# A change to a kernel

A Trainium2 kernel in raw Bass. Each change is traced through the code before it is run; then its result is given, and at the end why.

## The inputs

The reference program's inputs, by name, type and shape:

~~~text
L0_attn_hidden_states: float32 [8, 512, 128]
L0_attn_Wq: float32 [128, 128]
L0_attn_Wk: float32 [128, 128]
L0_attn_Wv: float32 [128, 128]
L0_attn_Wo: float32 [128, 128]
L0_ffn_gate_w: float32 [8, 128]
L0_ffn_expert_bias: float32 [8]
L0_ffn_w_up: float32 [8, 176, 128]
L0_ffn_w_down: float32 [8, 128, 176]
L0_ffn_shared_w_up: float32 [176, 128]
L0_ffn_shared_w_down: float32 [128, 176]
~~~

## The kernel

This version passes the check below.

~~~python
from contextlib import ExitStack
import numpy as np
import concourse.bass as bass
from concourse import mybir
F32 = mybir.dt.float32
BF16 = mybir.dt.bfloat16
U32 = mybir.dt.uint32
ALU = mybir.AluOpType
ACT = mybir.ActivationFunctionType
AX = mybir.AxisListType
P = 128
BATCH, SEQ, DIM = 8, 512, 128
HEADS = 16
HEAD = DIM // HEADS
CHUNKS = SEQ // P
GROUP = 4
GROUPS = HEADS // GROUP
EXPERTS, HID = 8, 176
TAIL = HID - P
TAIL_ROWS = 64
PAIRS = EXPERTS // 2
EPS = 1e-5
PARTS = 3
Q_PART = [0, 1, 2, 0, 1, 0]
K_PART = [0, 0, 0, 1, 1, 2]
SCORE_ROWS = HEAD * len(Q_PART)
MAX_ROWS = 96
NEG_ROW = 96
EXP_ROWS = NEG_ROW + PARTS
LEAD = 7
VCOLS = 32
STACKS = 2 * len(Q_PART)
SCALE = float(HEAD) ** 0.5
(UT1, OT, Y, X1T, GATE, SH_TAIL, SH_MAIN, XE0, XE1, XE2, UP0, UP1, UPT0, XE3, UP2, UP3, UPT1,
 UP4, UP5, UPT2, UP6, UP7, UPT3, DOWN) = range(24)
POST_USES = 25
XE_USE = [XE0, XE1, XE2, XE3]
UP_USE = [(UP0, UP1, UPT0), (UP2, UP3, UPT1), (UP4, UP5, UPT2), (UP6, UP7, UPT3)]
AUX_FIRST, AUX_USES = 6, 9
AUX_PROJ = [0, 1, 2, 4, 5]
AUX_NEGMAX = {1: 3, 2: 6, 3: 7}
def build_layer(nc, x, x_t, rope, consts, w_qkv, w_o, gate_w, bias, up_main, up_tail, down_main, down_tail,
                sh_up, sh_down, out):
    with ExitStack() as ctx:
        def sb(name, shape, dt=F32):
            return ctx.enter_context(nc.sbuf_tensor(name, shape, dt))
        def psum(name, shape, dt=F32):
            return ctx.enter_context(nc.psum_tensor(name, shape, dt))
        def sem(name):
            return ctx.enter_context(nc.semaphore(name))
        exp_ps = psum("exp_ps", [P, 2, SEQ])
        max_ps = psum("max_ps", [P, 2, SEQ])
        pv_ps = psum("pv_ps", [P, SEQ])
        aux_ps = psum("aux_ps", [P, SEQ])
        post_ps = psum("post_ps", [P, 2, SEQ])
        aux_bf = aux_ps[:, :].bitcast(BF16)
        q_op = sb("q_op", [P, HEADS, SEQ], BF16)
        k_op = sb("k_op", [P, HEADS, SEQ], BF16)
        v_op = sb("v_op", [P, 2, CHUNKS * HEADS, VCOLS])
        probs = sb("probs", [P, 2, GROUP, CHUNKS, SEQ])
        xt = sb("xt", [P, SEQ])
        xtok = sb("xtok", [P, CHUNKS, DIM])
        cos_sin = sb("cos_sin", [P, 2, SEQ])
        turned = sb("turned", [P, 2, 2, SEQ])
        roped = turned[:, :, 0, :]
        remain = turned[:, :, 1, :]
        part = sb("part", [P, 2, PARTS, SEQ], BF16)
        ident = sb("ident", [P, P])
        ident_bf = sb("ident_bf", [P, P], BF16)
        eid = sb("eid", [P, CHUNKS, EXPERTS])
        bias_sb = sb("bias_sb", [P, CHUNKS, EXPERTS])
        half_neg = sb("half_neg", [P, CHUNKS])
        negmax = sb("negmax", [P, 2, CHUNKS, GROUP])
        negrem = sb("negrem", [P, 2, CHUNKS, GROUP])
        negpart = sb("negpart", [P, 2, CHUNKS, GROUP, PARTS], BF16)
        negrow = sb("negrow", [2 * PARTS * 2, 2, SEQ], BF16)
        u_sb = sb("u_sb", [P, 2, SEQ])
        recip = sb("recip", [P, 2, CHUNKS * GROUP, 2])
        o_sb = sb("o_sb", [P, CHUNKS, DIM])
        ot_sb = sb("ot_sb", [P, SEQ])
        res = sb("res", [P, 2, CHUNKS, DIM])
        stats = sb("stats", [P, 2, CHUNKS, 6])
        mv = sb("mv", [P, 2, CHUNKS, 2])
        veps = sb("veps", [P, 2, CHUNKS])
        rstd = sb("rstd", [P, 2, CHUNKS])
        x1 = sb("x1", [P, CHUNKS, DIM])
        x1t = sb("x1t", [P, SEQ])
        y_out = sb("y_out", [P, CHUNKS, DIM])
        carrier = sb("carrier", [P, 1])
        gexp = sb("gexp", [P, CHUNKS, EXPERTS])
        gden = sb("gden", [P, CHUNKS, EXPERTS])
        score = sb("score", [P, CHUNKS, EXPERTS])
        biased = sb("biased", [P, CHUNKS, EXPERTS])
        top = sb("top", [P, CHUNKS, 8])
        top_id = sb("top_id", [P, CHUNKS, 8], U32)
        pick = sb("pick", [P, 2, CHUNKS, EXPERTS])
        picked = sb("picked", [P, CHUNKS, EXPERTS])
        gated = sb("gated", [P, CHUNKS, EXPERTS])
        xe = sb("xe", [P, 2, 2, CHUNKS, DIM], BF16)
        xet = sb("xet", [P, EXPERTS, SEQ], BF16)
        relu_bf = sb("relu_bf", [P, 2, 3, SEQ], BF16)
        hid = sb("hid", [P, PAIRS, 3, SEQ], BF16)
        stage = hid[:, :, :, :].rearrange("p a k s -> p (a k s)").bitcast(F32)
        upm_f = stage[:, 0:EXPERTS * P].rearrange("p (e n) -> p e n", e=EXPERTS)
        upt_f = stage[:, 1024:1024 + EXPERTS * TAIL_ROWS].rearrange("p (e n) -> p e n", e=EXPERTS)
        dnm_f = stage[:, 1536:1536 + EXPERTS * DIM].rearrange("p (e n) -> p e n", e=EXPERTS)
        dnt_f = stage[:, 2560:2560 + PAIRS * DIM].rearrange("p (e n) -> p e n", e=PAIRS)
        sh_relu = sb("sh_relu", [P, 2, SEQ])
        sh_hid = sh_relu
        wqkv_sb = sb("wqkv_sb", [P, 5, DIM])
        wo_sb = sb("wo_sb", [P, DIM])
        gate_sb = sb("gate_sb", [P, EXPERTS])
        upm = sb("upm", [P, EXPERTS, P], BF16)
        upt = sb("upt", [P, EXPERTS, TAIL_ROWS], BF16)
        dnm = sb("dnm", [P, EXPERTS, DIM], BF16)
        dnt = sb("dnt", [P, PAIRS, DIM], BF16)
        shup_sb = sb("shup_sb", [P, P + TAIL_ROWS])
        shdn_sb = sb("shdn_sb", [P, 3, DIM])
        qkv_w_loaded = sem("qkv_w_loaded")
        post_w_loaded = sem("post_w_loaded")
        weights_cast = sem("weights_cast")
        ones_set = sem("ones_set")
        ident_cast = sem("ident_cast")
        xt_loaded = sem("xt_loaded")
        xtok_loaded = sem("xtok_loaded")
        proj_filled = sem("proj_filled")
        negrow_filled = sem("negrow_filled")
        aux_drained = sem("aux_drained")
        rope_done = sem("rope_done")
        part0_done = sem("part0_done")
        remain_done = sem("remain_done")
        part1_done = sem("part1_done")
        part2_done = sem("part2_done")
        stacked = sem("stacked")
        placed = [sem(f"placed{g}") for g in range(GROUPS)]
        max_filled = sem("max_filled")
        max_taken = sem("max_taken")
        negsplit = sem("negsplit")
        negmax_placed = [sem("negmax_placed0"), sem("negmax_placed1")]
        exp_filled = sem("exp_filled")
        probs_ready = sem("probs_ready")
        pv_done = sem("pv_done")
        u_ready = sem("u_ready")
        post_filled = sem("post_filled")
        post_drained = [sem("post_drained0"), sem("post_drained1")]
        recip_done = sem("recip_done")
        o_ready = sem("o_ready")
        stats_done = [sem("stats1_done"), sem("stats2_done")]
        aggr_done = [sem("aggr1_done"), sem("aggr2_done")]
        norm_step = [sem("norm1_step"), sem("norm2_step")]
        route_step = sem("route_step")
        gated_ready = sem("gated_ready")
        xe_ready = sem("xe_ready")
        hid_ready = sem("hid_ready")
        sh_ready = sem("sh_ready")
        stored = sem("stored")
        ROUTE_STEPS = 7
        def at_least(eng, s, value):
            if isinstance(value, int) and value <= 0:
                return
            eng.wait_ge(s, value)
        def aux_proj(b, first, k):
            return k if first else AUX_USES * b + (AUX_FIRST - AUX_USES + AUX_PROJ[k])
        def aux_negmax(b, g, last):
            if g == 0:
                return AUX_USES * b + (AUX_FIRST - 1)
            return AUX_USES * b + (AUX_FIRST + (g - 1 if last else AUX_NEGMAX[g]))
        def post_full(c, n):
            return POST_USES * c + (n + 2)
        def wait_post_bank(eng, c, n):
            at_least(eng, post_drained[n % 2], (13 * c + (n // 2 + 1)) if n % 2 == 0 else (12 * c + n // 2))
        def wait_post_drained(eng, c, n):
            eng.wait_ge(post_drained[n % 2], (13 * c + (n // 2 + 2)) if n % 2 == 0 else (12 * c + (n // 2 + 1)))
        stack_dram = nc.dram_tensor("stack_dram", (2, 2, HEADS, SCORE_ROWS, SEQ), BF16, kind="Internal").ap()
        x_v = x.rearrange("(b c p) d -> b p c d", b=BATCH, p=P)
        out_v = out.rearrange("(b c p) d -> b p c d", b=BATCH, p=P)
        xt_v = x_t.rearrange("d (b s) -> b d s", b=BATCH)
        block = ctx.enter_context(nc.Block())
        @block.sync
        def _(sp):
            def load_xt(b, first):
                if not first:
                    sp.wait_ge(proj_filled, 5 * b)
                sp.dma_start(xt[:, :], xt_v[b]).then_inc(xt_loaded, 16)
            def load_xtok(c):
                at_least(sp, stats_done[0], 4 * c)
                sp.dma_start(xtok[:, :, :], x_v[c]).then_inc(xtok_loaded, 16)
            def stack_part(b, par, which, n):
                sp.wait_ge((part0_done, part1_done, part2_done)[n], 2 * b + which + 1)
                for slot, part_of in enumerate((Q_PART, K_PART)[which]):
                    if part_of == n:
                        dst = stack_dram[par, which, :, HEAD * slot:HEAD * slot + HEAD, :]
                        sp.dma_start(dst, part[:, which, n, :]).then_inc(stacked, 16)
            def stack_q_k(b, par):
                if not isinstance(b, int) or b >= 2:
                    sp.wait_ge(placed[GROUPS - 1], 32 * (b - 1))
                for which, n in ((0, 0), (0, 1), (1, 0), (0, 2), (1, 1), (1, 2)):
                    stack_part(b, par, which, n)
            def place(b, par, g):
                if g == 0:
                    sp.wait_ge(stacked, 16 * STACKS * (b + 1))
                at_least(sp, exp_filled, 64 * (b - 1) + 16 * (g + 1))
                heads = slice(GROUP * g, GROUP * g + GROUP)
                for which, op in enumerate((q_op, k_op)):
                    sp.dma_start(op[0:SCORE_ROWS, heads, :], stack_dram[par, which, heads].rearrange("h r s -> r h s"))\
                      .then_inc(placed[g], 16)
            def place_negmax(b, g, last=False):
                sp.wait_ge(aux_drained, aux_negmax(b, g, last) + 1)
                for j in range(GROUP):
                    sp.dma_start(q_op[NEG_ROW:NEG_ROW + PARTS, GROUP * g + j, :],
                                 negrow[PARTS * j:PARTS * j + PARTS, g % 2, :]).then_inc(negmax_placed[g % 2], 16)
            def iteration(b, par, first, last):
                if not last:
                    load_xt(b + 1, False)
                if not first:
                    load_xtok(b - 1)
                    place(b, par, 3)
                place_negmax(b, 1, last)
                if not last:
                    stack_q_k(b + 1, 1 - par)
                place_negmax(b, 2, last)
                if not last:
                    place(b + 1, 1 - par, 0)
                    place(b + 1, 1 - par, 1)
                place_negmax(b, 3, last)
                if not last:
                    place(b + 1, 1 - par, 2)
                    place_negmax(b + 1, 0)
            load_xt(0, True)
            sp.dma_start(wqkv_sb[:, :, :], w_qkv.rearrange("j d o -> d j o")).then_inc(qkv_w_loaded, 16)
            sp.dma_start(cos_sin[:, :, :], rope.rearrange("j d s -> d j s")).then_inc(qkv_w_loaded, 16)
            sp.dma_start(ident[:, :], consts[:, 0:P]).then_inc(qkv_w_loaded, 16)
            sp.dma_start(eid[:, :, :], consts[:, P:P + CHUNKS * EXPERTS].rearrange("p (c e) -> p c e", c=CHUNKS))\
              .then_inc(qkv_w_loaded, 16)
            sp.wait_ge(ones_set, 7)
            stack_q_k(0, 0)
            for g in range(GROUPS):
                place(0, 0, g)
            place_negmax(0, 0)
            for dst, src in ((wo_sb[:, :], w_o), (gate_sb[:, :], gate_w), (bias_sb[:, :, :], bias),
                             (upm_f[:, :, :], up_main), (upt_f[:, :, :], up_tail), (dnm_f[:, :, :], down_main),
                             (dnt_f[0:TAIL, :, :], down_tail[:, 0]),
                             (dnt_f[TAIL_ROWS:TAIL_ROWS + TAIL, :, :], down_tail[:, 1]),
                             (shup_sb[:, :], sh_up), (shdn_sb[:, 0, :], sh_down[0:P, :]),
                             (shdn_sb[0:TAIL, 1, :], sh_down[P:HID, :]),
                             (shdn_sb[TAIL_ROWS:TAIL_ROWS + TAIL, 2, :], sh_down[P:HID, :])):
                sp.dma_start(dst, src).then_inc(post_w_loaded, 16)
            iteration(0, 0, True, False)
            with sp.Fori(1, BATCH - 2, 2) as i:
                for u in range(2):
                    iteration(i + u, (1 + u) % 2, False, False)
            iteration(BATCH - 1, (BATCH - 1) % 2, False, True)
            load_xtok(BATCH - 1)
        @block.tensor
        def _(pe):
            mm = nc.tensor.matmul
            def project(b, first, k):
                if k == 0:
                    pe.wait_ge(xt_loaded, 16 * b + 16)
                    if first:
                        pe.wait_ge(qkv_w_loaded, 64)
                at_least(pe, aux_drained, aux_proj(b, first, k))
                if k < 4:
                    mm(aux_ps[:, :], wqkv_sb[:, k, :], xt[:, :], start=True, stop=True).then_inc(proj_filled, 1)
                    return
                for c in range(CHUNKS):
                    last = mm(aux_ps[:, P * c:P * c + P], xt[:, P * c:P * c + P], wqkv_sb[:, 4, :],
                              start=True, stop=True)
                last.then_inc(proj_filled, 1)
            def max_scores(b, h, c):
                if h % GROUP == 0 and c == 0:
                    pe.wait_ge(placed[h // GROUP], 32 * b + 32)
                at_least(pe, max_taken, 64 * b + (4 * h + c - 1))
                mm(max_ps[:, c % 2, :], q_op[0:MAX_ROWS, h, P * c:P * c + P], k_op[0:MAX_ROWS, h, :],
                   start=True, stop=True).then_inc(max_filled, 1)
            def exp_scores(b, h, c):
                if h % GROUP == 0 and c == 0:
                    g = h // GROUP
                    pe.wait_ge(negmax_placed[g % 2], 128 * b + 64 * (g // 2 + 1))
                at_least(pe, probs_ready, 64 * b + (4 * h + c - 1))
                mm(exp_ps[:, c % 2, :], k_op[0:EXP_ROWS, h, P * c:P * c + P], q_op[0:EXP_ROWS, h, :],
                   start=True, stop=True).then_inc(exp_filled, 1)
            def negmax_rows(b, g, last=False):
                pe.wait_ge(negsplit, 16 * b + 4 * (g + 1))
                pe.wait_ge(aux_drained, aux_negmax(b, g, last))
                for c in range(CHUNKS):
                    t = nc.tensor.transpose(aux_bf[0:12, P * c:P * c + P],
                                            negpart[:, g % 2, c].rearrange("p j n -> p (j n)"), ident_bf[:, :])
                t.then_inc(negrow_filled, 1)
            def values(b, par, g, c, half):
                if g < 0:
                    par = 1 - par
                if g == 0 and c == 0 and half == 0:
                    pe.wait_ge(aux_drained, v_drained[0])
                opens, closes = g % 2 == 0 and c == 0, g % 2 == 1 and c == CHUNKS - 1
                if (opens and half == 1) or (closes and half == 0):
                    return
                if half == 0 or closes:
                    pe.wait_ge(probs_ready, 64 * b + (16 * g + 13 + c))
                    if g >= 0 and opens:
                        at_least(pe, u_ready, 2 * b + g // 2)
                cols = slice(0, SEQ) if opens or closes else slice(SEQ // 2 * half, SEQ // 2 * (half + 1))
                for j in range(GROUP):
                    h = GROUP * (g % GROUPS) + j
                    m = mm(pv_ps[VCOLS * j:VCOLS * j + VCOLS, cols], v_op[:, par, HEADS * c + h, :],
                           probs[:, g % 2, j, c, cols], start=opens, stop=closes)
                if half == 1 or opens:
                    m.then_inc(pv_done, 1)
            def transposes(dst, src, filled):
                for c in range(CHUNKS):
                    t = nc.tensor.transpose(dst[:, P * c:P * c + P], src(c), ident[:, :])
                t.then_inc(filled, 1)
            def u_half0(b):
                pe.wait_ge(u_ready, 2 * b + 1)
                at_least(pe, post_drained[0], 13 * b)
                transposes(post_ps[:, 0, :], lambda c: u_sb[:, 0, P * c:P * c + P], post_filled)
            def down(c, tokens, pairs):
                bank = post_ps[:, DOWN % 2, :]
                if pairs[0] == 0 and tokens[0] == 0:
                    wait_post_bank(pe, c, DOWN)
                    pe.wait_ge(sh_ready, 2 * c + 2)
                    mm(bank, q_op[64:MAX_ROWS, 0, 0:P], q_op[64:MAX_ROWS, 0, :], start=True, stop=False)
                if tokens[0] == 0:
                    pe.wait_ge(hid_ready, 4 * c + (pairs[-1] + 1))
                for k in tokens:
                    dst, tok = bank[:, P * k:P * k + P], slice(P * k, P * k + P)
                    if pairs[0] == 0:
                        half, col = k // 2, P * (k % 2)
                        mm(dst, sh_hid[:, 0, tok], shdn_sb[:, 0, :], start=False, stop=False)
                        mm(dst, sh_hid[:, 1, col:col + P], shdn_sb[:, 1 + half, :], start=False, stop=False)
                    for pair in pairs:
                        for e in range(2):
                            mm(dst, hid[:, pair, e, tok], dnm[:, 2 * pair + e, :], start=False, stop=False)
                        m = mm(dst, hid[:, pair, 2, tok], dnt[:, pair, :], start=False, stop=(pair == PAIRS - 1 and k == CHUNKS - 1))
                if pairs[-1] == PAIRS - 1:
                    m.then_inc(post_filled, 1)
            def post(c, n):
                wait_post_bank(pe, c, n)
                bank = post_ps[:, n % 2, :]
                if n == UT1:
                    pe.wait_ge(u_ready, 2 * c + 2)
                    transposes(bank, lambda k: u_sb[:, 1, P * k:P * k + P], post_filled)
                elif n == OT:
                    wait_post_drained(pe, c, UT1)
                    transposes(bank, lambda k: o_sb[:, k, :], post_filled)
                elif n == Y:
                    wait_post_drained(pe, c, OT)
                    for k in range(CHUNKS):
                        m = mm(bank[:, P * k:P * k + P], ot_sb[:, P * k:P * k + P], wo_sb[:, :], start=True, stop=True)
                    m.then_inc(post_filled, 1)
                elif n == X1T:
                    pe.wait_ge(norm_step[0], 4 * c + 4)
                    transposes(bank, lambda k: x1[:, k, :], post_filled)
                elif n == GATE:
                    wait_post_drained(pe, c, X1T)
                    for k in range(CHUNKS):
                        m = mm(bank[:, EXPERTS * k:EXPERTS * k + EXPERTS], x1t[:, P * k:P * k + P], gate_sb[:, :],
                               start=True, stop=True)
                    m.then_inc(post_filled, 1)
                elif n == SH_MAIN:
                    mm(bank, shup_sb[:, 0:P], x1t[:, :], start=True, stop=True).then_inc(post_filled, 1)
                elif n == SH_TAIL:
                    for half in range(2):
                        row = TAIL_ROWS * half
                        m = mm(bank[row:row + TAIL_ROWS, 0:SEQ // 2], shup_sb[:, P:P + TAIL_ROWS],
                               x1t[:, SEQ // 2 * half:SEQ // 2 * (half + 1)], start=True, stop=True)
                    m.then_inc(post_filled, 1)
                elif n in XE_USE:
                    pair = XE_USE.index(n)
                    pe.wait_ge(xe_ready, 8 * c + 2 * pair + 2)
                    bank_bf = bank.bitcast(BF16)
                    for e in range(2):
                        for k in range(CHUNKS):
                            t = nc.tensor.transpose(bank_bf[:, SEQ * e + P * k:SEQ * e + P * k + P],
                                                    xe[:, pair % 2, e, k, :], ident_bf[:, :])
                    t.then_inc(post_filled, 1)
                else:
                    pair = [n in uses for uses in UP_USE].index(True)
                    kind = UP_USE[pair].index(n)
                    wait_post_drained(pe, c, XE_USE[pair])
                    if kind < 2:
                        e = 2 * pair + kind
                        mm(bank, upm[:, e, :], xet[:, e, :], start=True, stop=True).then_inc(post_filled, 1)
                    else:
                        for half in range(2):
                            e = 2 * pair + half
                            r = TAIL_ROWS * half
                            m = mm(bank[r:r + TAIL_ROWS, :], upt[:, e, :], xet[:, e, :], start=True, stop=True)
                        m.then_inc(post_filled, 1)
            def misc(b, at, first, last):
                if not last and at in PROJ_AT:
                    project(b + 1, False, PROJ_AT[at])
                if at in NEGMAX_AT:
                    g = NEGMAX_AT[at]
                    if g:
                        negmax_rows(b, g, last)
                    elif not last:
                        negmax_rows(b + 1, 0)
                if not first:
                    for n in POST_AT.get(at, ()):
                        post(b - 1, n)
                    if at in DOWN_AT:
                        down(b - 1, *DOWN_AT[at])
                if at == (15, 3):
                    u_half0(b)
            v_drained = [0]
            def iteration(b, par, first, last):
                v_drained[0] = aux_proj(b, first, 4) + 1
                for s in range(HEADS):
                    for c in range(CHUNKS):
                        hm = s + LEAD
                        exp_scores(b, s, c)
                        if hm < HEADS:
                            max_scores(b, hm, c)
                        elif not last:
                            max_scores(b + 1, hm - HEADS, c)
                        if c % 2 == 0 and (s >= GROUP or (s < 3 and not first)):
                            values(b, par, s // GROUP - 1, s % GROUP, c // 2)
                        if s == 2 and c % 2 == 1 and not first:
                            values(b, par, -1, 3, c // 2)
                        misc(b, (s, c), first, last)
            for k in range(5):
                project(0, True, k)
            for h in range(LEAD):
                for c in range(CHUNKS):
                    max_scores(0, h, c)
                if h == GROUP:
                    pe.wait_ge(ident_cast, 1)
                    negmax_rows(0, 0)
            pe.wait_ge(ones_set, 7)
            iteration(0, 0, True, False)
            pe.wait_ge(weights_cast, 4)
            pe.wait_ge(post_w_loaded, 16 * 12)
            with pe.Fori(1, BATCH - 2, 2) as i:
                for u in range(2):
                    iteration(i + u, (1 + u) % 2, False, False)
            iteration(BATCH - 1, (BATCH - 1) % 2, False, True)
            for c in range(CHUNKS):
                for half in range(2):
                    values(BATCH, BATCH % 2, -1, c, half)
            for n in range(DOWN):
                post(BATCH - 1, n)
                if n == UP7:
                    down(BATCH - 1, range(CHUNKS), (0, 1, 2))
            down(BATCH - 1, range(CHUNKS), (3,))
        @block.scalar
        def _(act):
            def probabilities(b, s, c):
                act.wait_ge(exp_filled, 64 * b + (4 * s + c + 1))
                g = s // GROUP
                if s % GROUP == 0:
                    at_least(act, pv_done, 16 * b + (4 * (g - 2) + c + 1))
                nc.scalar.activation(probs[:, g % 2, s % GROUP, c, :], exp_ps[:, c % 2, :], ACT.Exp,
                                     scale=SCALE).then_inc(probs_ready, 1)
            def take_v(b, par, first):
                act.wait_ge(proj_filled, 5 * b + 5)
                if first:
                    act.wait_ge(ones_set, 7)
                at_least(act, pv_done, 16 * (b - 1))
                src = aux_ps[:, :].rearrange("p (a w j d) -> p w a j d", w=2, j=GROUP, d=HEAD)
                dst = v_op[:, par, :, :].rearrange("p (a w j) n -> p w a j n", w=2, j=GROUP)
                for w in range(2):
                    off = (HEAD + 1) * w
                    m = nc.scalar.activation(dst[:, w, :, :, off:off + HEAD], src[:, w], ACT.Copy)
                m.then_inc(aux_drained, 1)
            def take_negmax_rows(b, g):
                act.wait_ge(negrow_filled, 4 * b + g + 1)
                at_least(act, negmax_placed[g % 2], 128 * b + 64 * (g // 2))
                nc.scalar.activation(negrow[:, g % 2, :], aux_bf[0:12, 0:SEQ], ACT.Copy).then_inc(aux_drained, 1)
            def first_part(b, which):
                act.wait_ge(rope_done, 2 * b + which + 1)
                at_least(act, stacked, 16 * STACKS * b)
                nc.scalar.activation(part[:, which, 0, :], roped[:, which, :], ACT.Copy).then_inc(part0_done, 1)
            def second_part(b, which):
                act.wait_ge(remain_done, 2 * b + which + 1)
                nc.scalar.activation(part[:, which, 1, :], remain[:, which, :], ACT.Copy).then_inc(part1_done, 1)
            def take_u(b, half):
                act.wait_ge(pv_done, 16 * b + 8 * (half + 1))
                at_least(act, post_filled, POST_USES * (b - 1) + 1 if half == 0 else POST_USES * b)
                nc.scalar.activation(u_sb[:, half, :], pv_ps[:, :], ACT.Copy).then_inc(u_ready, 1)
            def post(c, n):
                act.wait_ge(post_filled, post_full(c, n))
                bank = post_ps[:, n % 2, :]
                done = post_drained[n % 2]
                if n == OT:
                    nc.scalar.activation(ot_sb[:, :], bank, ACT.Copy).then_inc(done, 1)
                elif n == X1T:
                    nc.scalar.activation(x1t[:, :], bank, ACT.Copy).then_inc(done, 1)
                elif n == GATE:
                    at_least(act, route_step, ROUTE_STEPS * c)
                    nc.scalar.activation(gexp[:, :, :].rearrange("p c e -> p (c e)"), bank[:, 0:CHUNKS * EXPERTS],
                                         ACT.Exp, scale=-1.0).then_inc(done, 1)
                elif n == SH_MAIN:
                    nc.scalar.activation(sh_relu[:, 0, :], bank, ACT.Relu).then_inc(done, 1)
                elif n == SH_TAIL:
                    nc.scalar.activation(sh_relu[:, 1, 0:SEQ // 2], bank[:, 0:SEQ // 2], ACT.Relu).then_inc(done, 1)
                elif n in XE_USE:
                    pair = XE_USE.index(n)
                    nc.scalar.activation(xet[:, 2 * pair:2 * pair + 2, :].rearrange("p e s -> p (e s)"),
                                         bank.bitcast(BF16), ACT.Copy).then_inc(done, 1)
                else:
                    pair = [n in uses for uses in UP_USE].index(True)
                    kind = UP_USE[pair].index(n)
                    if kind == 0:
                        at_least(act, hid_ready, 4 * c + max(pair - 1, 0))
                    nc.scalar.activation(relu_bf[:, pair % 2, kind, :], bank, ACT.Relu).then_inc(done, 1)
            def square_shared(c):
                wait_post_drained(act, c, SH_TAIL)
                wait_post_drained(act, c, SH_MAIN)
                nc.scalar.activation(sh_hid[:, 0, :], sh_relu[:, 0, :], ACT.Square).then_inc(sh_ready, 1)
                nc.scalar.activation(sh_hid[:, 1, 0:SEQ // 2], sh_relu[:, 1, 0:SEQ // 2], ACT.Square).then_inc(sh_ready, 1)
            def misc(b, par, at, first, last):
                if at == TAKE_U_AT[0]:
                    take_u(b, 0)
                if at == TAKE_U_AT[1] and not first:
                    take_u(b - 1, 1)
                if not last:
                    if PROJ_AT.get(at) == 4:
                        take_v(b + 1, 1 - par, False)
                    if at in FIRST_PART_AT:
                        first_part(b + 1, FIRST_PART_AT.index(at))
                    if at in SECOND_PART_AT:
                        second_part(b + 1, SECOND_PART_AT.index(at))
                if at in NEGMAX_AT:
                    g = NEGMAX_AT[at]
                    if g:
                        take_negmax_rows(b, g)
                    elif not last:
                        take_negmax_rows(b + 1, 0)
                if not first:
                    for n in POST_AT.get(at, ()):
                        if n in ACT_POST:
                            post(b - 1, n)
                    if at == SHARED_AT:
                        square_shared(b - 1)
            def iteration(b, par, first, last):
                for s in range(HEADS):
                    for c in range(CHUNKS):
                        probabilities(b, s, c)
                        misc(b, par, (s, c), first, last)
            first_part(0, 0)
            second_part(0, 0)
            first_part(0, 1)
            second_part(0, 1)
            take_v(0, 0, True)
            take_negmax_rows(0, 0)
            iteration(0, 0, True, False)
            with act.Fori(1, BATCH - 2, 2) as i:
                for u in range(2):
                    iteration(i + u, (1 + u) % 2, False, False)
            iteration(BATCH - 1, (BATCH - 1) % 2, False, True)
            take_u(BATCH - 1, 1)
            for n in range(POST_USES - 1):
                if n in ACT_POST:
                    post(BATCH - 1, n)
                if n == SH_MAIN:
                    square_shared(BATCH - 1)
        @block.vector
        def _(dve):
            def wait_alone(s, value):
                dve.wait_ge(s, value)
                nc.vector.memset(carrier[:, :], 0.0)
            def row_max(b, h, c):
                dve.wait_ge(max_filled, 64 * b + (4 * h + c + 1))
                j = h % GROUP
                nc.vector.tensor_reduce(negmax[:, (h // GROUP) % 2, c, j:j + 1], max_ps[:, c % 2, :],
                                        AX.X, ALU.max, negate=True).then_inc(max_taken, 1)
            def split_negmax(b, g, k):
                w = g % 2
                m, r = negmax[:, w], negrem[:, w]
                dst = [negpart[:, w, :, :, n] for n in range(PARTS)]
                if k == 0:
                    dve.wait_ge(max_taken, 64 * b + 16 * (g + 1))
                    at_least(dve, negrow_filled, 4 * b + (g - 1))
                    nc.vector.tensor_copy(dst[0], m).then_inc(negsplit, 1)
                    return
                dve.wait_ge(negsplit, 16 * b + 4 * g + k)
                if k == 1:
                    nc.vector.tensor_tensor(r, m, dst[0], ALU.subtract).then_inc(negsplit, 1)
                elif k == 2:
                    nc.vector.tensor_copy(dst[1], r).then_inc(negsplit, 1)
                else:
                    nc.vector.tensor_tensor(dst[2], r, dst[1], ALU.subtract).then_inc(negsplit, 1)
            def turn(b, k):
                dve.wait_ge(proj_filled, 5 * b + k + 1)
                at_least(dve, part2_done, 2 * b)
                nc.vector.tensor_tensor(turned[:, k // 2, k % 2, :], aux_ps[:, :], cos_sin[:, k % 2, :],
                                        ALU.mult).then_inc(aux_drained, 1)
            def denominators(c, half):
                dve.wait_ge(post_filled, POST_USES * c + (2 if half else 1))
                v = post_ps[:, 0, :].rearrange("p (a n) -> p a n", n=VCOLS)
                nc.vector.reciprocal(recip[:, half], v[:, :, HEAD:2 * HEAD + 2:HEAD + 1]).then_inc(recip_done, 1)
            def normalise_o(c, half):
                v = post_ps[:, 0, :].rearrange("p (a n) -> p a n", n=VCOLS)
                dve.wait_ge(recip_done, 2 * c + half + 1)
                at_least(dve, post_filled, POST_USES * c)
                for w in range(2):
                    lo = (HEAD + 1) * w
                    src = v[:, :, lo:lo + HEAD].rearrange("p (k j) d -> p k j d", j=GROUP)
                    r = recip[:, half, :, w:w + 1].rearrange("p (k j) o -> p k j o", j=GROUP)
                    first_head = HEAD * (2 * GROUP * half + GROUP * w)
                    dst = o_sb[:, :, first_head:first_head + GROUP * HEAD].rearrange("p k (j d) -> p k j d", j=GROUP)
                    m = nc.vector.tensor_tensor(dst, src, r.to_broadcast([P, CHUNKS, GROUP, HEAD]), ALU.mult)
                m.then_inc(post_drained[0], 1)
            def residual(c, which, n):
                dve.wait_ge(post_filled, post_full(c, n))
                at_least(dve, norm_step[which], 4 * c)
                if which == 0:
                    dve.wait_ge(xtok_loaded, 16 * c + 16)
                other = (xtok, x1)[which]
                nc.vector.tensor_tensor(res[:, which].rearrange("p c d -> p (c d)"), post_ps[:, n % 2, :],
                                        other[:, :, :].rearrange("p c d -> p (c d)"), ALU.add)\
                  .then_inc(post_drained[n % 2], 1)
            def statistics(c, which, n):
                wait_post_drained(dve, c, n)
                for k in range(CHUNKS):
                    nc.vector.bn_stats(stats[:, which, k, :], res[:, which, k, :]).then_inc(stats_done[which], 1)
            def mean_and_variance(c, which):
                wait_alone(stats_done[which], 4 * c + 4)
                for k in range(CHUNKS):
                    nc.vector.bn_aggr(mv[:, which, k, :], stats[:, which, k, :]).then_inc(aggr_done[which], 1)
            def route(c, k):
                base = ROUTE_STEPS * c
                if k == 0:
                    wait_post_drained(dve, c, GATE)
                    nc.vector.tensor_scalar(gden[:, :, :], gexp[:, :, :], 1.0, None, ALU.add).then_inc(route_step, 1)
                elif k == 1:
                    dve.wait_ge(route_step, base + 1)
                    nc.vector.reciprocal(score[:, :, :], gden[:, :, :]).then_inc(route_step, 1)
                elif k == 2:
                    dve.wait_ge(route_step, base + 2)
                    nc.vector.tensor_tensor(biased[:, :, :], score[:, :, :], bias_sb[:, :, :], ALU.add)\
                      .then_inc(route_step, 1)
                elif k == 3:
                    wait_alone(route_step, base + 3)
                    for chunk in range(CHUNKS):
                        m = nc.vector.max(top[:, chunk, :], biased[:, chunk, :])
                    m.then_inc(route_step, 1)
                elif k == 4:
                    wait_alone(route_step, base + 4)
                    for chunk in range(CHUNKS):
                        m = nc.vector.max_index(top_id[:, chunk, :], top[:, chunk, :], biased[:, chunk, :])
                    m.then_inc(route_step, 1)
                elif k == 5:
                    dve.wait_ge(route_step, base + 5)
                    for w in range(2):
                        m = nc.vector.tensor_tensor(pick[:, w], eid[:, :, :],
                                                    top_id[:, :, w:w + 1].to_broadcast([P, CHUNKS, EXPERTS]),
                                                    ALU.is_equal)
                    m.then_inc(route_step, 1)
                elif k == 6:
                    dve.wait_ge(route_step, base + 6)
                    nc.vector.tensor_tensor(picked[:, :, :], pick[:, 0], pick[:, 1], ALU.add).then_inc(route_step, 1)
                else:
                    dve.wait_ge(route_step, base + 7)
                    at_least(dve, xe_ready, 8 * c)
                    nc.vector.tensor_tensor(gated[:, :, :], picked[:, :, :], score[:, :, :], ALU.mult)\
                      .then_inc(gated_ready, 1)
            def take_xet(c, n):
                dve.wait_ge(post_filled, post_full(c, n))
                pair = XE_USE.index(n)
                nc.vector.tensor_copy(xet[:, 2 * pair:2 * pair + 2, :].rearrange("p e s -> p (e s)"),
                                      post_ps[:, n % 2, :].bitcast(BF16)).then_inc(post_drained[n % 2], 1)
            def square_hidden(c, pair):
                for n in UP_USE[pair][1:]:
                    wait_post_drained(dve, c, n)
                src = relu_bf[:, pair % 2].rearrange("p k s -> p (k s)")
                nc.vector.tensor_tensor(hid[:, pair].rearrange("p k s -> p (k s)"), src, src, ALU.mult)\
                  .then_inc(hid_ready, 1)
            def misc(b, at, first, last):
                s, c = at
                if not last and PROJ_AT.get(at, 4) < 4:
                    turn(b + 1, PROJ_AT[at])
                k = CHUNKS * (s % GROUP) + c - (CHUNKS - 1)
                g = (s - s % GROUP + LEAD) // GROUP
                if 0 <= k < 4:
                    if g < GROUPS:
                        split_negmax(b, g, k)
                    elif not last:
                        split_negmax(b + 1, 0, k)
                if not first:
                    if at == UT1_AT[0]:
                        denominators(b - 1, 1)
                    elif at == UT1_AT[1]:
                        normalise_o(b - 1, 1)
                    for which, n in enumerate((Y, DOWN)):
                        if at == RESIDUAL_AT[which]:
                            residual(b - 1, which, n)
                        if at == STATS_AT[which]:
                            statistics(b - 1, which, n)
                        if which == 0 and at == AGGR_AT:
                            mean_and_variance(b - 1, 0)
                    for n in POST_AT.get(at, ()):
                        if n in DVE_POST:
                            take_xet(b - 1, n)
                    for k in ROUTE_AT.get(at, ()):
                        route(b - 1, k)
                    if at in SQUARE_AT:
                        square_hidden(b - 1, SQUARE_AT.index(at))
                if at == (15, 3):
                    denominators(b, 0)
                    if not first:
                        mean_and_variance(b - 1, 1)
                    normalise_o(b, 0)
            def iteration(b, first, last):
                for s in range(HEADS):
                    for c in range(CHUNKS):
                        hm = s + LEAD
                        if hm < HEADS:
                            row_max(b, hm, c)
                        elif not last:
                            row_max(b + 1, hm - HEADS, c)
                        misc(b, (s, c), first, last)
            dve.wait_ge(qkv_w_loaded, 64)
            nc.vector.tensor_copy(ident_bf[:, :], ident[:, :]).then_inc(ident_cast, 1)
            for k in range(4):
                turn(0, k)
            for h in range(LEAD):
                for c in range(CHUNKS):
                    row_max(0, h, c)
                if h == GROUP - 1:
                    for k in range(4):
                        split_negmax(0, 0, k)
            iteration(0, True, False)
            dve.wait_ge(post_w_loaded, 16 * 12)
            with dve.Fori(1, BATCH - 2, 2) as i:
                for u in range(2):
                    iteration(i + u, False, False)
            iteration(BATCH - 1, False, True)
            for n in range(DOWN + 1):
                if n == UT1:
                    denominators(BATCH - 1, 1)
                    normalise_o(BATCH - 1, 1)
                if n in (Y, DOWN):
                    which = (Y, DOWN).index(n)
                    residual(BATCH - 1, which, n)
                    statistics(BATCH - 1, which, n)
                    mean_and_variance(BATCH - 1, which)
                if n in DVE_POST:
                    take_xet(BATCH - 1, n)
                if n == GATE:
                    for k in range(ROUTE_STEPS + 1):
                        route(BATCH - 1, k)
                for pair in range(PAIRS):
                    if n == UP_USE[pair][2]:
                        square_hidden(BATCH - 1, pair)
        @block.gpsimd
        def _(pool):
            def rope_sum(b, which):
                pool.wait_ge(aux_drained, rope_ready[which])
                nc.gpsimd.tensor_tensor(roped[:, which, :], turned[:, which, 0, :], turned[:, which, 1, :], ALU.add)\
                  .then_inc(rope_done, 1)
            def remainder(b, which):
                pool.wait_ge(part0_done, 2 * b + which + 1)
                pool.wait_ge(rope_done, 2 * b + which + 1)
                nc.gpsimd.tensor_tensor(remain[:, which, :], roped[:, which, :], part[:, which, 0, :], ALU.subtract)\
                  .then_inc(remain_done, 1)
            def third_part(b, which):
                pool.wait_ge(part1_done, 2 * b + which + 1)
                pool.wait_ge(remain_done, 2 * b + which + 1)
                nc.gpsimd.tensor_tensor(part[:, which, 2, :], remain[:, which, :], part[:, which, 1, :], ALU.subtract)\
                  .then_inc(part2_done, 1)
            rope_ready = [0, 0]
            def split_q_k(b, first):
                for which in range(2):
                    rope_ready[which] = aux_proj(b, first, 2 * which + 1) + 1
                rope_sum(b, 0)
                remainder(b, 0)
                rope_sum(b, 1)
                third_part(b, 0)
                remainder(b, 1)
                third_part(b, 1)
            def normalise(c, which):
                step, base = norm_step[which], 4 * c
                pool.wait_ge(aggr_done[which], 4 * c + 4)
                nc.gpsimd.tensor_tensor(res[:, which], res[:, which],
                                        mv[:, which, :, 0:1].to_broadcast([P, CHUNKS, DIM]), ALU.subtract)\
                  .then_inc(step, 1)
                nc.gpsimd.tensor_scalar(veps[:, which, :], mv[:, which, :, 1], EPS, 1.0, ALU.add, ALU.mult)\
                  .then_inc(step, 1)
                pool.wait_ge(step, base + 2)
                nc.gpsimd.tensor_tensor(rstd[:, which, :], veps[:, which, :], half_neg[:, :], ALU.pow).then_inc(step, 1)
                pool.wait_ge(step, base + 3)
                if which == 0:
                    at_least(pool, post_filled, POST_USES * c)
                    at_least(pool, stats_done[1], 4 * c)
                else:
                    at_least(pool, stored, 16 * c)
                nc.gpsimd.tensor_tensor((x1, y_out)[which][:, :, :], res[:, which],
                                        rstd[:, which, :].unsqueeze(2).to_broadcast([P, CHUNKS, DIM]), ALU.mult)\
                  .then_inc(step, 1)
            def scale_tokens(c):
                pool.wait_ge(gated_ready, c + 1)
                pool.wait_ge(norm_step[0], 4 * c + 4)
                for e in range(EXPERTS):
                    pair = e // 2
                    if e % 2 == 0:
                        at_least(pool, post_filled,
                                 post_full(c, XE_USE[pair - 2]) if pair >= 2 else POST_USES * c)
                    nc.gpsimd.tensor_tensor(xe[:, pair % 2, e % 2], x1[:, :, :],
                                            gated[:, :, e:e + 1].to_broadcast([P, CHUNKS, DIM]), ALU.mult)\
                      .then_inc(xe_ready, 1)
            def finish(c):
                normalise(c, 1)
                pool.wait_ge(norm_step[1], 4 * c + 4)
                pool.dma_start(out_v[c], y_out[:, :, :]).then_inc(stored, 16)
            def iteration(b, first, last):
                if not last:
                    split_q_k(b + 1, False)
                if not first:
                    normalise(b - 1, 0)
                    scale_tokens(b - 1)
                    finish(b - 1)
            nc.gpsimd.memset(k_op[:, :, :], 1.0).then_inc(ones_set, 1)
            nc.gpsimd.memset(q_op[:, :, :], 0.0).then_inc(ones_set, 1)
            nc.gpsimd.memset(v_op[:, :, :, :], 0.0).then_inc(ones_set, 1)
            nc.gpsimd.memset(dnt_f[:, :, :], 0.0).then_inc(ones_set, 1)
            nc.gpsimd.memset(half_neg[:, :], -0.5).then_inc(ones_set, 1)
            nc.gpsimd.memset(shdn_sb[:, 1:3, :], 0.0).then_inc(ones_set, 1)
            pool.wait_ge(ones_set, 3)
            v = v_op[:, :, :, :].rearrange("p t (a w j) n -> p t w a j n", w=2, j=GROUP)
            for t in range(2):
                for w in range(2):
                    col = HEAD + (HEAD + 1) * w
                    m = nc.gpsimd.memset(v[:, t, w, :, :, col:col + 1], 1.0)
            m.then_inc(ones_set, 1)
            split_q_k(0, True)
            pool.wait_ge(post_w_loaded, 16 * 12)
            for dst, src in ((upm, upm_f), (upt, upt_f), (dnm, dnm_f), (dnt, dnt_f)):
                nc.gpsimd.tensor_copy(dst[:, :, :], src[:, :, :]).then_inc(weights_cast, 1)
            iteration(0, True, False)
            with pool.Fori(1, BATCH - 2, 2) as i:
                for u in range(2):
                    iteration(i + u, False, False)
            iteration(BATCH - 1, False, True)
            normalise(BATCH - 1, 0)
            scale_tokens(BATCH - 1)
            finish(BATCH - 1)
            pool.wait_ge(stored, 16 * BATCH)
PROJ_AT = {(0, 1): 0, (0, 3): 1, (1, 1): 2, (2, 1): 3, (3, 3): 4}
FIRST_PART_AT = ((2, 0), (3, 0))
SECOND_PART_AT = ((2, 3), (4, 0))
NEGMAX_AT = {(1, 3): 1, (5, 3): 2, (9, 3): 3, (13, 3): 0}
TAKE_U_AT = ((11, 1), (2, 3))
UT1_AT = ((3, 1), (3, 2))
POST_AT = {(3, 1): (UT1,), (4, 1): (OT,), (4, 3): (Y,), (6, 3): (X1T,), (7, 1): (GATE,), (7, 3): (SH_TAIL,),
           (8, 1): (SH_MAIN,), (9, 3): (XE0,), (10, 1): (XE1,), (10, 3): (XE2,), (11, 1): (UP0, UP1),
           (11, 3): (UPT0, XE3), (12, 1): (UP2, UP3), (12, 3): (UPT1, UP4), (13, 1): (UP5, UPT2),
           (13, 3): (UP6, UP7), (14, 1): (UPT3,)}
DOWN_AT = {(14, 3): (range(0, 2), (0, 1, 2)), (15, 1): (range(2, 4), (0, 1, 2)), (15, 3): (range(0, 4), (3,))}
RESIDUAL_AT = ((4, 3), (15, 3))
STATS_AT = ((5, 0), (15, 3))
AGGR_AT = (5, 1)
ROUTE_AT = {(7, 2): (0, 1), (7, 3): (2,), (8, 0): (3,), (8, 1): (4,), (8, 2): (5,), (8, 3): (6, 7)}
SHARED_AT = (9, 0)
SQUARE_AT = ((12, 0), (13, 0), (13, 2), (14, 2))
DVE_POST = (XE1, XE3)
ACT_POST = (OT, X1T, GATE, SH_TAIL, SH_MAIN, XE0, XE2) + sum(UP_USE, ())
def shape_constants():
    f = np.float32
    base = f(10000.0 * (SEQ / 256.0) ** (HEAD / (HEAD - 2)))
    inv_freq = (f(1.0) / base ** (np.arange(0, HEAD, 2, dtype=f) / f(HEAD))).astype(f)
    angle = np.arange(SEQ, dtype=f)[None, :] * np.tile(inv_freq, 2 * HEADS)[:, None]
    sign = np.tile(np.repeat(np.array([-1.0, 1.0], f), HEAD // 2), HEADS)[:, None]
    rope = np.stack([np.cos(angle), sign * np.sin(angle)]).astype(f)
    numbers = np.tile(np.arange(EXPERTS, dtype=f), (P, CHUNKS))
    return rope, np.concatenate([np.eye(P, dtype=f), numbers], axis=1)
def kernel(**inputs):
    import concourse.bacc as bacc
    from concourse.bass_utils import run_bass_kernel_spmd
    g = {k.removeprefix("L0_"): np.asarray(v) for k, v in inputs.items()}
    x = g["attn_hidden_states"].reshape(BATCH * SEQ, DIM)
    turn = np.concatenate([np.arange(1, HEAD, 2), np.arange(0, HEAD, 2)])
    rotated = (HEAD * np.arange(HEADS)[:, None] + turn[None, :]).reshape(-1)
    wq, wk, wv = (g[f"attn_W{n}"] for n in "qkv")
    up, down = g["ffn_w_up"], g["ffn_w_down"]
    up_t = up.transpose(2, 0, 1)
    down_t = down.transpose(0, 2, 1)
    rope, consts = shape_constants()
    arrays = {
        "x": x,
        "x_t": x.T,
        "rope": rope,
        "consts": consts,
        "w_qkv": np.stack([wq.T, wq[rotated].T, wk.T, wk[rotated].T, wv.T]),
        "w_o": g["attn_Wo"].T,
        "gate_w": g["ffn_gate_w"].T,
        "bias": np.broadcast_to(g["ffn_expert_bias"], (P, CHUNKS, EXPERTS)),
        "up_main": up_t[:, :, :P],
        "up_tail": np.pad(up_t[:, :, P:], ((0, 0), (0, 0), (0, TAIL_ROWS - TAIL))),
        "down_main": down_t[:, :P].transpose(1, 0, 2),
        "down_tail": down_t[:, P:].reshape(PAIRS, 2, TAIL, DIM).transpose(2, 1, 0, 3),
        "sh_up": np.pad(g["ffn_shared_w_up"].T, ((0, 0), (0, TAIL_ROWS - TAIL))),
        "sh_down": g["ffn_shared_w_down"].T,
    }
    nc = bacc.Bacc("TRN2", target_bir_lowering=False, num_devices=1)
    args, sent = {}, {}
    for name, a in arrays.items():
        a = np.ascontiguousarray(a)
        sent[f"in_{name}"] = a
        args[name] = nc.dram_tensor(f"in_{name}", a.shape, mybir.dt.from_np(a.dtype), kind="ExternalInput").ap()
    out = nc.dram_tensor("out_y", (BATCH * SEQ, DIM), F32, kind="ExternalOutput").ap()
    build_layer(nc, out=out, **args)
    r = run_bass_kernel_spmd(nc, [sent], core_ids=[0])
    return r.results[0]["out_y"].reshape(BATCH, SEQ, DIM)
~~~

## The check

Each version is built for the chip and then run in the instruction-level simulator with its race detector on. The run must end, and the outputs must be finite and agree with the reference within bounds. A version can fail by a data race, a semaphore race, a deadlock, NaN or inf, wrong values, a read of memory that it has not written, or a refusal by the build. The simulator fills memory that was never written with NaN and refuses most reads of bytes that still belong to an earlier tile.

## Change 1, to the kernel above

~~~diff
--- before.py
+++ after.py
@@ -37,8 +37,8 @@
 XE_USE = [XE0, XE1, XE2, XE3]
 UP_USE = [(UP0, UP1, UPT0), (UP2, UP3, UPT1), (UP4, UP5, UPT2), (UP6, UP7, UPT3)]
 AUX_FIRST, AUX_USES = 6, 9
-AUX_PROJ = [0, 1, 2, 4, 5]
-AUX_NEGMAX = {1: 3, 2: 6, 3: 7}
+AUX_PROJ = [0, 1, 2, 3, 5]
+AUX_NEGMAX = {1: 4, 2: 6, 3: 7}
 def build_layer(nc, x, x_t, rope, consts, w_qkv, w_o, gate_w, bias, up_main, up_tail, down_main, down_tail,
                 sh_up, sh_down, out):
     with ExitStack() as ctx:
@@ -681,7 +681,7 @@
                 if not first:
                     if at == UT1_AT[0]:
                         denominators(b - 1, 1)
-                    elif at == UT1_AT[1]:
+                    if at == UT1_AT[1]:
                         normalise_o(b - 1, 1)
                     for which, n in enumerate((Y, DOWN)):
                         if at == RESIDUAL_AT[which]:
@@ -837,23 +837,24 @@
             scale_tokens(BATCH - 1)
             finish(BATCH - 1)
             pool.wait_ge(stored, 16 * BATCH)
-PROJ_AT = {(0, 1): 0, (0, 3): 1, (1, 1): 2, (2, 1): 3, (3, 3): 4}
-FIRST_PART_AT = ((2, 0), (3, 0))
-SECOND_PART_AT = ((2, 3), (4, 0))
-NEGMAX_AT = {(1, 3): 1, (5, 3): 2, (9, 3): 3, (13, 3): 0}
-TAKE_U_AT = ((11, 1), (2, 3))
-UT1_AT = ((3, 1), (3, 2))
-POST_AT = {(3, 1): (UT1,), (4, 1): (OT,), (4, 3): (Y,), (6, 3): (X1T,), (7, 1): (GATE,), (7, 3): (SH_TAIL,),
-           (8, 1): (SH_MAIN,), (9, 3): (XE0,), (10, 1): (XE1,), (10, 3): (XE2,), (11, 1): (UP0, UP1),
-           (11, 3): (UPT0, XE3), (12, 1): (UP2, UP3), (12, 3): (UPT1, UP4), (13, 1): (UP5, UPT2),
-           (13, 3): (UP6, UP7), (14, 1): (UPT3,)}
-DOWN_AT = {(14, 3): (range(0, 2), (0, 1, 2)), (15, 1): (range(2, 4), (0, 1, 2)), (15, 3): (range(0, 4), (3,))}
-RESIDUAL_AT = ((4, 3), (15, 3))
-STATS_AT = ((5, 0), (15, 3))
-AGGR_AT = (5, 1)
-ROUTE_AT = {(7, 2): (0, 1), (7, 3): (2,), (8, 0): (3,), (8, 1): (4,), (8, 2): (5,), (8, 3): (6, 7)}
+PROJ_AT = {(0, 1): 0, (0, 3): 1, (1, 1): 2, (1, 3): 3, (4, 3): 4}
+FIRST_PART_AT = ((1, 3), (2, 3))
+SECOND_PART_AT = ((2, 2), (3, 2))
+NEGMAX_AT = {(2, 1): 1, (6, 1): 2, (10, 1): 3, (14, 1): 0}
+TAKE_U_AT = ((11, 2), (2, 3))
+UT1_AT = ((3, 1), (3, 1))
+POST_AT = {(3, 1): (UT1,), (3, 3): (OT,), (4, 1): (Y,), (6, 2): (X1T,), (7, 0): (GATE,), (7, 1): (SH_TAIL,),
+           (8, 1): (SH_MAIN,), (9, 1): (XE0,), (9, 3): (XE1,), (10, 3): (XE2, UP0), (11, 0): (UP1,),
+           (11, 1): (UPT0,), (11, 3): (XE3, UP2), (12, 1): (UP3,), (12, 2): (UPT1,), (12, 3): (UP4, UP5),
+           (13, 1): (UPT2, UP6), (13, 3): (UP7, UPT3)}
+DOWN_AT = {(14, 0): (range(0, 1), (0, 1, 2)), (14, 3): (range(1, 3), (0, 1, 2)),
+           (15, 1): (range(3, 4), (0, 1, 2)), (15, 3): (range(0, 4), (3,))}
+RESIDUAL_AT = ((4, 1), (15, 3))
+STATS_AT = ((4, 2), (15, 3))
+AGGR_AT = (4, 2)
+ROUTE_AT = {(7, 1): (0, 1), (7, 2): (2,), (7, 3): (3,), (8, 0): (4,), (8, 1): (5,), (8, 2): (6, 7)}
 SHARED_AT = (9, 0)
-SQUARE_AT = ((12, 0), (13, 0), (13, 2), (14, 2))
+SQUARE_AT = ((11, 3), (12, 3), (13, 2), (14, 1))
 DVE_POST = (XE1, XE3)
 ACT_POST = (OT, X1T, GATE, SH_TAIL, SH_MAIN, XE0, XE2) + sum(UP_USE, ())
 def shape_constants():
~~~

### Trace

1. The hunks, in order.
 - `AUX_PROJ` becomes [0,1,2,3,5] and `AUX_NEGMAX` {1:4,2:6,3:7}. They set waits on `aux_drained` around the single bank `aux_ps`.
 - In the vector `misc`, `elif at == UT1_AT[1]` becomes `if`. It touches `recip`, `o_sb` and post bank 0.
 - The schedule tables move. `PROJ_AT`, `FIRST_PART_AT`, `SECOND_PART_AT` and `NEGMAX_AT` touch `aux_ps`, `turned`, `part`, `negrow`. `TAKE_U_AT` moves a read of `pv_ps`. `UT1_AT`, `POST_AT` and `DOWN_AT` touch the two post banks. The residual, statistics, aggregation and route tables touch `res`, `stats`, `mv` and the gate tiles; `SQUARE_AT` touches `relu_bf` and `hid`.
 - No shape or allocation changes.

2. Do the aux numbers match tensor issue order? `aux_proj(b+1, False, k)` is 9b+6+AUX_PROJ[k], and `aux_negmax(b,g)` is 9b+6+AUX_NEGMAX[g].
 - New order: proj 0 (0,1), 1 (0,3), 2 (1,1), 3 (1,3), negmax 1 at (2,1), proj 4 (4,3), negmax 2 (6,1), 3 (10,1), 0 (14,1).
 - The offsets are 0,1,2,3,4,5,6,7,8. For b=0 they run 6..14, after the prologue's 0..5; for b=1, 15..23.
 - For b=7, no projection is issued and `g - 1` gives 69,70,71, following iteration 6's last use, 68. Each use waits for every earlier drain, so vector and scalar increments are serialised. The numbering is exact.

3. Can rope work run too early or lock up? Pool takes `rope_ready` = 9b+8 and 9b+10, the counts after turns 1 and 3. `turn` waits `part2_done` ≥ 2(b+1), which protects `turned`.
 - Scalar order: first_part 0 (1,3), negmax rows (2,1), second_part 0 (2,2), first_part 1 (2,3), second_part 1 (3,2).
 - Pool order: rope_sum 0, remainder 0, rope_sum 1, third 0, remainder 1, third 1. `remainder(0)` needs only first_part 0. `rope_sum 1` needs vector (1,3). `remainder(1)` needs third 0, fed by scalar (2,2), and first_part 1 (2,3). No edge points forward.
 - `first_part` waits `stacked` 192(b+1), which sync issues in iteration b-1. Middle trip b=3: 768, all of batches 0..3. Batch 4's stack DMAs begin only after its part 0 exists, so they cannot fill that count.

4. Are the split negated maxima ready at (2,1)? Vector k=0..3 for group 1 falls at (0,3),(1,0),(1,1),(1,2). Group 2 ends at (5,2), group 3 at (9,2), next group 0 at (13,2). Each precedes its transpose slot, and `negsplit` guards it. `exp_scores` for group 1 is at (4,0). Sync must place those rows first, and before that needs only `place(b,3)`, waiting for 64b exponent results. `negrow` still waits for its earlier placement DMAs.

5. Does the later V projection overwrite live V? `take_v(b+1)` at (4,3) waits `pv_done` ≥ 16b; the last value matmul of batch b-1 is at (2,3). The opposite parity slice is then free. The consumer waits `v_drained`; for batch 1 that is 9-3+5+1 = 12, the count after use 11. It closes.

6. Is `take_u(b,0)` at (11,2) satisfiable? Groups 0 and 1 give eight `pv_done`, the eighth from the values call at tensor (11,2). That call needs `probs_ready` 64b+32, long met. Group 2 opens at (12,0) behind `u_ready` 2b+1; its exp matmul needs probabilities only through (11,2). No cycle.

7. What does the `if` do with both `UT1_AT` entries at (3,1)? `denominators` runs, then `normalise_o` waits `recip_done` 2c+2 before reading `recip`. UT1 needs scalar's (2,3) copy. The old `elif` would have dropped normalisation; the new line runs both, and OT at (3,3) waits for the UT1 drain.

8. Do posts keep ascending numbers? Flattened `POST_AT` gives 0,1,2,3,4,5,6,7,8,9 and 10, then 11, 12, 13 and 14, 15, 16, 17 and 18, 19 and 20, 21 and 22. None is missing.
 - Two posts in one slot always use opposite banks. UP0 (10) waits for bank 0 at 13c+6, XE1's drain at vector (9,3). UP2 (14) waits for 13c+8, UPT0's drain at scalar (11,1), and for XE1's drain. UP4 (17) waits for UP3's drain at (12,1). UP7 (21) waits for UPT2's at (13,1).
 - For c=0, UP2 needs 8: one u_half0 and seven even posts. Middle c=3: 39+8=47, the same set.

9. Can `relu_bf` reuse lock scalar? UP4 at (12,3) waits `hid_ready` 4c+1 from vector (11,3), which needs UPT0 at scalar (11,1). UP6 at (13,1) waits 4c+2 from vector (12,3), needing UPT1 at (12,2). Square 2 at (13,2) needs UPT2 at (13,1), square 3 at (14,1) needs UPT3 at (13,3). Vector at (11,3) takes XE3 first, which tensor fills without waiting on that square. All dependencies are earlier.

10. Does the regrouped `DOWN_AT` keep the accumulation valid? At (14,0), tokens {0}, the opening zero matmul uses rows 64..95 of `q_op`, beyond placed rows 0..47, so they stay 0. It waits bank 1 at 12c+11, UP7's drain, and `sh_ready` 2c+2.
 - The next wait is `hid_ready` 4c+3. Tokens {1,2} at (14,3) and {3} at (15,1) inherit it. Final tokens 0..3 with pair 3 wait 4c+4. Every token gets its shared part once and each pair once.
 - The Trainium skill's PSUM page says a start clears bits over the whole bank and quadrants. Only the opener starts, and no other bank 1 post falls between.

11. Are residual and routing ordered? Y, `residual` at (4,1) after OT's drain at (3,3); statistics and aggregation share (4,2), in code order, behind post and `stats_done` waits. `wait_alone` precedes `bn_aggr`. X1T at (6,2) waits `norm_step` 4c+4. GATE drains at (7,0), route 0,1 at (7,1), 2 at (7,2), 3,4,5, then 6,7 at (8,2). Every stage waits for the previous step count, so the same-engine read hazard named by the Trainium skill's VectorE page is covered.

12. Does the ending agree? Its loops use numeric order with the full down call, unaffected by slot tables. `load_xtok(7)` and the final pool wait remain matched.

13. The riskiest new access is the early DOWN opener and its `hid` reads at (14,0), closed by `wait_post_bank` at 12c+11 and `hid_ready` 4c+3. Nothing traced leaves an unordered access, a miscount or a cycle. The forecast is a pass.

Verdict before the run: it passes the check (chance of passing: 94 in 100).

### Result

The version passed the check.

## Why change 1 passed

A near version deadlocked:

~~~text
DeadlockException: Deadlock detected!
simulate(): machine quiescent with 19 timeline(s) still parked — deadlock:
  Core 0: PE waits for ACT, ACT waits for PE.
  The program has branches, so an instruction said to be still to come may never run.
  Core 0: PE is stuck at I-1112 (Matmult, kernel.py:311): post_drained0 (Sem130) is 1 and must
~~~

From that version to this one:

~~~diff
--- before.py
+++ after.py
@@ -682,5 +682,5 @@
                     if at == UT1_AT[0]:
                         denominators(b - 1, 1)
-                    elif at == UT1_AT[1]:
+                    if at == UT1_AT[1]:
                         normalise_o(b - 1, 1)
                     for which, n in enumerate((Y, DOWN)):
~~~

The easiest place to break is the second half of attention normalisation. `UT1_AT = ((3, 1), (3, 1))` puts `denominators` and `normalise_o` in one slot. With `if at == UT1_AT[1]:` both run in order, and `dve.wait_ge(recip_done, 2 * c + half + 1)` guards the reciprocals.

The near version kept `elif`, and equal slots make that branch unreachable, so `normalise_o(b - 1, 1)` never ran in an iteration. For c = 0, `normalise_o(0, 0)` at (15, 3) raises `post_drained0` to 1. The increment owed after `UT1` is missing. `OT` executes `wait_post_drained(pe, c, UT1)`, which needs 13·0 + 0 + 2 = 2. The message shows a PE Matmult stuck with `post_drained0` at 1; the target is cut off, and the `OT` transpose is the likely instruction. ACT likely waits in `post` for `OT`, for `post_filled` 3, which PE cannot supply.

The deciding rule comes from the code: every bank 0 use owes one drain, 13 per batch (`u_half0` plus 12 even posts), and later waits count on all of them. The other moved slots still match their counts: projection 3 now comes before the negated-maximum rows of group 1, and `AUX_PROJ` and `AUX_NEGMAX` are renumbered to match, so aux offsets run 0 to 8, posts run 0 to 22, and `down` still waits for bank 1 at 12c + 11 and `hid_ready` at 4c + 3.

On a chip. No chip run of this version is shown, and a pass in the simulator leaves that open.

The trace in hindsight. The forecast was right. Step 7 decided it: it saw that `elif` "would have dropped normalisation" and that `OT` waits for that drain, which the near run confirms. The aux numbers in step 2, bank counts in step 8 and `hid_ready` counts in steps 9 and 10 recount correctly.

Step 12 is false in "the full down call": the ending makes two calls, pairs `(0, 1, 2)` after `UP7` and pairs `(3,)` after the loop. The conclusion stands, since `UPT3`, the post between them, uses bank 0 and `DOWN` uses bank 1.

Step 4 is too narrow in "needs only `place(b,3)`": sync first also runs `load_xt(b + 1, False)`, which waits for `proj_filled` 5(b + 1), and `load_xtok(b - 1)`, which waits for `stats_done[0]` 4(b - 1). Both counts are reached by work of iteration b - 1 or earlier, so its conclusion stands.

The pass settles, for the simulator, the cycle doubts of steps 3, 6 and 9. No step rested on left-out lines.

To carry over. When a schedule change gives two actions the same slot, check that their dispatch is not an `if`/`elif` chain, and recount each semaphore increment that the skipped branch would owe to a later wait.
